# A change to a kernel

A Trainium2 kernel in raw Bass. Each change is traced through the code before it is run; then its result is given, and at the end why.

## The inputs

From the reference program:

~~~python
kernel_name = 'mk_recurrent_d1_jaxref_r8_3ba1ff'
~~~

The reference program's inputs, by name, type and shape:

~~~text
L0_attn_hidden_states: float32 [16, 256, 128]
L0_attn_w_dec_attn: float32 [128, 128]
L0_attn_w_out: float32 [128, 256]
L0_attn_b_out: float32 [128]
L0_ffn_wqkv: float32 [2, 128, 1536]
L0_ffn_q_scale: float32 [2, 64]
L0_ffn_k_scale: float32 [2, 64]
L0_ffn_wo: float32 [2, 512, 128]
L0_ffn_ln_g: float32 [2, 128]
L0_ffn_ln_b: float32 [2, 128]
L0_ffn_w1: float32 [2, 128, 682]
L0_ffn_b1: float32 [2, 682]
L0_ffn_w2: float32 [2, 341, 128]
L0_ffn_b2: float32 [2, 128]
~~~

## The kernel

This version passes the check below. Parts that the changes do not touch are left out, as marked.

~~~python
import numpy as np
import concourse.bass as bass
from concourse import mybir
from contextlib import ExitStack
F32 = mybir.dt.float32
BF16 = mybir.dt.bfloat16
ALU = mybir.AluOpType
ACT = mybir.ActivationFunctionType
AXX = mybir.AxisListType.X
P = 128
BATCH = 16
SEQ = 256
TPS = SEQ // P
NT = BATCH * TPS
D = 128
HALF = D // 2
LAYERS = 2
HEADS = 8
DH = 64
# ... lines 20 to 22 left out
HID = int(D * 4 * 2 / 3)
HC = 114
NHC = 3
HSIZE = [HC, HC, HID - 2 * HC]
EPS = 1e-5
MASKED = -(2.0 ** 126)
QK_SCALE = 8.0
def program(nc, x, w_dec, w_outT, b_out, wqkv, qk_scale, wo, ln_gb, w1, b1, w2, b2,
            rope, masks, identity, out):
    with ExitStack() as ctx:
        def sb(name, shape, dt=F32):
            return ctx.enter_context(nc.sbuf_tensor(name, shape, dt))
        def sem(name):
            return ctx.enter_context(nc.semaphore(name))
        x_in = sb("x_in", [P, NT, D])
        x_res = sb("x_res", [P, NT, D])
        s_all = sb("s_all", [P, NT, D])
        h_shift = sb("h_shift", [P, NT, HALF])
        ident = sb("ident", [P, P])
        ident_bf = sb("ident_bf", [P, P], BF16)
        mask_f32 = sb("mask_f32", [P, 2 * 4 * P + 3 * P])
        mask_sb = sb("mask_sb", [P, 2 * 4 * P + 3 * P], BF16)
        win_mask = [mask_sb[:, t * 4 * P:(t + 1) * 4 * P] for t in range(TPS)]
        dec_mask = mask_sb[:, 8 * P:11 * P]
        rope_sb = sb("rope_sb", [P, 4, TPS, DH])
        rope_l = sb("rope_l", [P, 4, TPS, DH])
        qk_scale_sb = sb("qk_scale_sb", [P, LAYERS, 4, DH])
        w_dec_sb = sb("w_dec_sb", [P, D])
        w_out_sb = sb("w_out_sb", [P, 2, D])
        b_out_sb = sb("b_out_sb", [P, D])
        wqkv_sb = sb("wqkv_sb", [P, LAYERS, 3 * INNER])
        wo_sb = sb("wo_sb", [P, LAYERS, NCH, D])
# ... lines 55 to 59 left out
        w2_sb = sb("w2_sb", [HC, LAYERS, NHC, D])
        b2_sb = sb("b2_sb", [P, LAYERS, D])
        minus_half = sb("minus_half", [P, 2 * HEADS])
        stats = sb("stats", [P, TPS, 12])
        mean_var = sb("mean_var", [P, TPS, 2])
# ... lines 65 to 71 stand in the diff
        d_rden = sb("d_rden", [P, TPS])
        dp = sb("dp", [P, 3 * P])
        dpT = sb("dpT", [P, 3 * P])
        dctx = sb("dctx", [P, TPS, D])
        dctxT = sb("dctxT", [P, SEQ])
        x_stage = sb("x_stage", [P, TPS, D])
        hT = sb("hT", [P, SEQ + 1])
# ... lines 79 to 90 left out
        kT = sb("kT", [P, NCH, SEQ])
# ... lines 92 to 97 left out
        rden = sb("rden", [P, 2, 4])
        pT = sb("pT", [P, 2, 4 * P])
        o_sb = sb("o_sb", [P, INNER])
        oT = sb("oT", [P, NCH, P])
        hn = sb("hn", [P, TPS, D])
# ... lines 103 to 117 stand in the diff
        rstd_made = sem("rstd_made")
        xn_ready = sem("xn_ready")
        xn_saved = sem("xn_saved")
        xnT_ready = sem("xnT_ready")
# ... lines 122 to 129 stand in the diff
        drden_ready = sem("drden_ready")
        dpT_ready = sem("dpT_ready")
        dpT_copied = sem("dpT_copied")
        dctx_ready = sem("dctx_ready")
        dctx_scaled = sem("dctx_scaled")
        dctxT_ready = sem("dctxT_ready")
        dctxT_copied = sem("dctxT_copied")
        dout_ready = sem("dout_ready")
        tanh_done = sem("tanh_done")
# ... lines 139 to 158 left out
        v_copied = sem("v_copied")
# ... lines 160 to 176 left out
        hnT_ready = sem("hnT_ready")
        hnT_copied = sem("hnT_copied")
        up_ready = sem("up_ready")
        gelu_ready = sem("gelu_ready")
        hid_ready = sem("hid_ready")
# ... lines 182 to 191 stand in the diff
            return buf[:, bass.ds(TPS * s, TPS), :]
        def heads(ap):
            return ap.rearrange("p (h e) -> p h e", e=DH)
        def later(count):
            return not (isinstance(count, int) and count == 0)
        def swapped(ap):
            return ap.rearrange("p (h k e) -> p h k e", k=2, e=DH // 2)[:, :, ::-1, :]
        def table(i, t):
            return rope_l[:, i, t, :].unsqueeze(1).broadcast_to([P, HEADS, DH])
# ... lines 201 to 206 stand in the diff
            turn(-1, 1, {1, 2, 3, 4})
            with engine.Fori(0, BATCH - TPS) as s:
                for t in range(TPS):
                    turn(s, t, {0, 1, 2, 3, 4})
            turn(BATCH - 2, 0, {0, 1, 2, 3})
# ... lines 212 to 224 stand in the diff
            ]
            assert len(loads) == N_CONST
            for dst, src in loads:
                sp.dma_start(dst, src).then_inc(const_loaded, 16)
            with sp.Fori(0, LAYERS) as l:
                sp.wait_ge(seq_done, l * BATCH + BATCH)
                sp.dma_start(w1_sb[:], w1[bass.ds(l, 1)].rearrange("a p f -> (a p) f")).then_inc(w1_loaded, 16)
                with sp.Fori(0, BATCH) as s:
                    m = l * BATCH + s
                    sp.wait_ge(shifted, m * 32 + 32)
                    sp.wait_ge(x_done, m * TPS + TPS)
                    sp.dma_start(h_shift[1:P, bass.ds(TPS * s, TPS), :],
# ... lines 237 to 258 stand in the diff
                    pool.wait_ge(p_ready, 2 * n - 2)
                pool.tensor_tensor(rnorm[:, t, :], ssq_c[:], minus_half[:], ALU.pow).then_inc(rnorm_ready, 1)
            def q_sum(n, first):
                pool.wait_ge(qab_ready, n + 1)
                if not first:
                    pool.wait_ge(qT_ready, n)
                pool.tensor_tensor(qrot[:], qa[:], qb[:], ALU.add).then_inc(qrot_ready, 1)
            def k_sum(n, first):
                pool.wait_ge(kab_ready, n + 1)
                if not first:
                    pool.wait_ge(kT_ready, n)
                pool.tensor_tensor(krot[:], ka[:], kb[:], ALU.add).then_inc(krot_ready, 1)
            with pool.Fori(0, LAYERS) as l:
                n0 = l * NT
                pool.wait_ge(seq_done, l * BATCH + BATCH)
                def turn(s, t, steps):
                    n = n0 + TPS * s + t
                    if 2 in steps:
                        inverse_norms(t, n + 2, first=0 not in steps)
                        k_sum(n + 2, first=1 not in steps)
                    if 3 in steps:
                        q_sum(n + 3, first=2 not in steps)
                pipeline(pool, turn)
                with pool.Fori(0, BATCH) as s:
                    m = l * BATCH + s
                    inverse_std(m + BATCH)
                    pool.wait_ge(hn_ready, m + 1)
# ... lines 286 to 326 stand in the diff
            def token_shift(t, n):
                act.wait_ge(xT_ready, n + 1)
                act.activation(hT[0:HALF, t * P:(t + 1) * P], B[0][0:HALF, 0:P], ACT.Copy)
                act.activation(hT[HALF:P, t * P + 1:(t + 1) * P + 1], B[0][HALF:P, 0:P],
                               ACT.Copy).then_inc(hT_ready, 1)
            def squares(n, i, first):
                if not first:
# ... lines 334 to 336 left out
            def values(t, n, first, vmid_count):
                act.wait_ge(v_ready, n + 1)
                if not first:
# ... lines 340 to 342 left out
                act.activation(v_sb[:, t, :], B[2], ACT.Copy).then_inc(v_copied, 1)
            def q_transposed(n):
                act.wait_ge(qT_ready, n + 1)
                act.activation(qT[:].rearrange("p c n -> p (c n)"), B[6], ACT.Copy).then_inc(qT_copied, 1)
            def k_transposed(t, n):
                act.wait_ge(kT_ready, n + 1)
                act.activation(kT[:, :, t * P:(t + 1) * P], B[5].rearrange("p (c n) -> p c n", c=NCH),
                               ACT.Copy).then_inc(kT_copied, 1)
            def exps(t, n, e):
                act.wait_ge(nbias_ready, 2 * n + e + 1)
                for j in range(4):
                    h = 2 * j + e
                    ins = act.activation(prob[:, e, j * P:(j + 1) * P], B[3 + e][:, j * P:(j + 1) * P], ACT.Exp,
                                         bias=nbias[:, e, j:j + 1], scale=rnorm[:, t, h:h + 1],
                                         accum_out=den[:, e, j:j + 1])
                ins.then_inc(p_ready, 1)
            with act.Fori(0, LAYERS) as l:
                n0 = l * NT
                act.wait_ge(xn_saved, BATCH)
                act.wait_ge(seq_done, l * BATCH + BATCH)
                act.activation(x_stage[:], x_res[:, 0:TPS, :], ACT.Copy).then_inc(x_staged, TPS)
                def turn(s, t, steps):
                    n = n0 + TPS * s + t
                    u = 1 - t
                    if 0 in steps:
                        act.wait_ge(pTo_ready, n + 1)
                        act.activation(pT[:, 1, :], B[2], ACT.Copy).then_inc(pTo_copied, 1)
                    if 1 in steps:
                        exps(u, n + 1, 0)
                    if 3 in steps:
                        token_shift(u, n + 3)
                    if 1 in steps:
                        exps(u, n + 1, 1)
                    if 3 in steps:
                        squares(n + 3, 0, first=2 not in steps)
                    if 0 in steps:
                        act.wait_ge(oT_ready, n + 1)
                        act.activation(oT[:].rearrange("p c n -> p (c n)"), B[5], ACT.Copy).then_inc(oT_copied, 1)
                    if 3 in steps:
                        squares(n + 3, 1, first=2 not in steps)
                    if 2 in steps:
                        q_transposed(n + 2)
                        values(t, n + 2, first=0 not in steps, vmid_count=l * BATCH + s + 1)
                        k_transposed(t, n + 2)
                    if 4 in steps:
                        stage(s + 2, t, n + 4)
                pipeline(act, turn)
                def gelus(m):
                    for j in range(NHC):
                        act.wait_ge(up_ready, m * NHC + j + 1)
                        H = HSIZE[j]
                        act.activation(gl[0:H, j, :], B[j][0:H, SEQ:2 * SEQ], ACT.Gelu,
                                       bias=b1_l[0:H, NHC + j:NHC + j + 1]).then_inc(gelu_ready, 1)
                gelus(l * BATCH)
                with act.Fori(1, BATCH) as s:
# ... lines 398 to 419 stand in the diff
                for t in range(TPS):
                    ins = dve.bn_aggr(mean_var[:, t, :], stats[:, t, 0:6])
# ... lines 422 to 482 stand in the diff
                    dve.wait_ge(rnorm_ready, n)
                dve.tensor_reduce(ssq[:], sq[:], AXX, ALU.add).then_inc(ssq_summed, 1)
                dve.wait_ge(ssq_summed, n + 1)
                dve.tensor_scalar(ssq_c[:], ssq[:], 1e-24, None, ALU.max).then_inc(ssq_ready, 1)
            def rope_q(t, n, first):
                dve.wait_ge(sq_ready, 2 * n + 1)
                if not first:
                    dve.wait_ge(qrot_ready, n)
                dve.tensor_tensor(heads(qa[:]), heads(B[0]), table(0, t), ALU.mult)
                dve.tensor_tensor(qb[:].rearrange("p (h k e) -> p h k e", k=2, e=DH // 2), swapped(B[0]),
                                  table2(1, t), ALU.mult).then_inc(qab_ready, 1)
            def normed_k(t, n):
                dve.wait_ge(rnorm_ready, n + 1)
                dve.wait_ge(k_ready, n + 1)
                dve.tensor_tensor(heads(khat[:]), heads(B[1]),
                                  rnorm[:, t, HEADS:2 * HEADS].unsqueeze(2).broadcast_to([P, HEADS, DH]),
                                  ALU.mult).then_inc(khat_ready, 1)
            def rope_k(t, n, first):
                dve.wait_ge(khat_ready, n + 1)
                if not first:
                    dve.wait_ge(krot_ready, n)
                dve.tensor_tensor(heads(ka[:]), heads(khat[:]), table(2, t), ALU.mult)
                dve.tensor_tensor(kb[:].rearrange("p (h k e) -> p h k e", k=2, e=DH // 2), swapped(khat[:]),
                                  table2(3, t), ALU.mult).then_inc(kab_ready, 1)
            def middle_values(n):
                dve.wait_ge(v_copied, n + 1)
                dve.tensor_copy(v_mid[0:WIN, :], v_sb[0:WIN, 1, :])
                dve.tensor_copy(v_mid[WIN:P, :], v_sb[WIN:P, 0, :]).then_inc(vmid_ready, 1)
            def maxima(t, n, e):
# ... lines 512 to 515 left out
                dve.scalar_tensor_tensor(out=nbias[:, e, :], in0=smax[:, e, :], scalar=-1.0,
                                         in1=rnorm[:, t, e:HEADS:2], op0=ALU.mult,
                                         op1=ALU.mult).then_inc(nbias_ready, 1)
            with dve.Fori(0, LAYERS) as l:
                n0 = l * NT
                dve.wait_ge(seq_done, l * BATCH + BATCH)
                for i in range(4):
                    dve.tensor_tensor(rope_l[:, i], rope_sb[:, i],
                                            qk_scale_sb[:, bass.ds(l, 1), i, :].broadcast_to([P, TPS, DH]), ALU.mult)
# ... lines 525 to 527 left out
                def turn(s, t, steps):
                    n = n0 + TPS * s + t
                    u = 1 - t
                    if 0 in steps:
                        dve.wait_ge(p_ready, 2 * n + 2)
                        dve.reciprocal(rden[:], den[:]).then_inc(rden_ready, 1)
                        dve.wait_ge(pTe_ready, n + 1)
                        dve.tensor_copy(pT[:, 0, :], B[6]).then_inc(pTe_copied, 1)
                    if 1 in steps:
                        if t == 0:
                            middle_values(n + 1)
                        maxima(u, n + 1, 0)
                    if 2 in steps:
                        normed_k(t, n + 2)
                    if 1 in steps:
                        maxima(u, n + 1, 1)
                    if 0 in steps:
                        dve.wait_ge(rden_ready, n + 1)
                        dve.wait_ge(o_ready, n + 1)
                        dve.tensor_tensor(o_sb[:].rearrange("p (j e d) -> p j e d", e=2, d=DH),
                                          B[7].rearrange("p (j e d) -> p j e d", e=2, d=DH),
                                          rden[:].rearrange("p e j -> p j e").unsqueeze(3).broadcast_to([P, 4, 2, DH]),
                                          ALU.mult).then_inc(o_scaled, 1)
                    if 2 in steps:
                        rope_k(t, n + 2, first=1 not in steps)
                    if 3 in steps:
                        rope_q(u, n + 3, first=2 not in steps)
                        sums(n + 3, first=2 not in steps)
                    if 0 in steps:
                        dve.wait_ge(y_ready, n + 1)
                        xt = tile(x_res, TPS * s + t)
                        dve.tensor_tensor(xt, B[7][:, 0:D], xt, ALU.add).then_inc(x_done, 1)
                pipeline(dve, turn)
                def norm(s, m):
                    dve.wait_ge(shifted, 32 * m + 64)
                    dve.wait_ge(x_done, TPS * m + TPS)
                    for t in range(TPS):
                        dve.bn_stats(stats[:, t, 0:6], x_res[:, bass.ds(TPS * s + t, 1), 0:HALF].rearrange("p a d -> p (a d)"))
# ... lines 566 to 571 left out
                    dve.tensor_scalar(var_eps[:], mean_var[:, :, 1], EPS, None, ALU.add).then_inc(var_made, 1)
                def norm_apply(s, m, first=False):
                    dve.wait_ge(rstd_made, BATCH + m + 1)
                    if not first:
                        dve.wait_ge(hnT_ready, m)
                    for t in range(TPS):
                        norm_scale(hn[:, t, 0:HALF],
                                   x_res[:, bass.ds(TPS * s + t, 1), 0:HALF].rearrange("p a d -> p (a d)"), t)
                        norm_scale(hn[:, t, HALF:D], tile(h_shift, TPS * s + t), t, hn_ready if t == TPS - 1 else None)
                def normed(m):
                    dve.wait_ge(hnT_ready, m + 1)
                    dve.tensor_scalar(hnT[:], B[6][:, 0:SEQ], ln_l[:, 0:1], ln_l[:, 1:2], ALU.mult,
                                      ALU.add).then_inc(hnT_copied, 1)
                def hidden(m):
                    for j in range(NHC):
                        H = HSIZE[j]
                        dve.wait_ge(gelu_ready, m * NHC + j + 1)
                        dve.scalar_tensor_tensor(out=hidT[0:H, j, :], in0=B[j][0:H, 0:SEQ],
                                                 scalar=b1_l[0:H, j:j + 1],
                                                 in1=gl[0:H, j, :], op0=ALU.add, op1=ALU.mult).then_inc(hid_ready, 1)
                def added(s, m):
                    dve.wait_ge(b2_added, m + 1)
                    dve.wait_ge(down_ready, m + 1)
                    xp = pair(x_res, s)
                    dve.tensor_tensor(xp, psum[:, 3:5, 0:D], xp, ALU.add).then_inc(seq_done, 1)
                norm(0, l * BATCH)
                norm_apply(0, l * BATCH, first=True)
                norm(1, l * BATCH + 1)
                normed(l * BATCH)
                def turn(s, ahead):
                    m = l * BATCH + s
                    if ahead > 0:
                        norm_apply(s + 1, m + 1)
                    hidden(m)
                    if ahead > 0:
                        normed(m + 1)
                    if ahead > 1:
                        norm(s + 2, m + 2)
                    added(s, m)
                with dve.Fori(0, BATCH - 2) as s:
# ... lines 612 to 694 stand in the diff
                    pe.wait_ge(qab_ready, n)
                    pe.wait_ge(sq_ready, 2 * n - 1)
                pe.transpose(B[0][:, 0:P], x_stage[:, t, :], ident[:]).then_inc(xT_ready, 1)
            def project(l, t, i, ready):
# ... lines 699 to 701 left out
            def transpose4(bank, src, inc):
                for c in range(4):
                    ins = pe.transpose(bank[:, c * P:(c + 1) * P], src[:, c * P:(c + 1) * P], ident[:])
                ins.then_inc(inc, 1)
            def scores(t, n, e):
# ... lines 707 to 710 left out
                pe.matmul(S, ident_bf[:], win_mask[t], start=True, stop=False, skip_group_check=True)
                for j in range(4):
                    o = slice(j * P, (j + 1) * P)
                    if t == 0:
                        ins = pe.matmul(S[:, o], qT[r, j, :], kT[r, j, 0:P], start=False, stop=j == 3,
                                        skip_group_check=True)
                    else:
                        pe.matmul(S[0:WIN, o].rearrange("p (w k) -> p w k", w=2), qT[r, j, 0:WIN],
                                  kT[r, j, :].rearrange("p (w k) -> p w k", k=WIN)[:, 2:0:-1, :], start=False,
                                  stop=j == 3, skip_group_check=True)
                        ins = pe.matmul(S[WIN:P, o], qT[r, j, WIN:P], kT[r, j, P:2 * P], start=False, stop=j == 3,
                                        skip_group_check=True)
                ins.then_inc(s_ready, 1)
            def apply_values(t, n, s_count):
                pe.wait_ge(v_copied, n + 1)
# ... lines 726 to 736 left out
            def output(l, n):
                pe.wait_ge(oT_copied, n + 1)
                for c in range(NCH):
                    ins = pe.matmul(B[7][:, 0:D], oT[:, c, :],
# ... lines 741 to 743 left out
            with pe.Fori(0, LAYERS) as l:
                n0 = l * NT
                pe.wait_ge(seq_done, l * BATCH + BATCH)
                def turn(s, t, steps):
                    n = n0 + TPS * s + t
                    u = 1 - t
# ... lines 750 to 758 stand in the diff
                        scores(u, n + 1, 0)
                    if 2 in steps:
                        if 0 in steps:
                            pe.wait_ge(pTo_copied, n + 1)
                        elif 1 in steps:
                            pe.wait_ge(v_copied, n + 2)
                        project(l, t, 2, v_ready)
                    if 3 in steps:
                        x_transpose(u, n + 3, first=2 not in steps)
                    if 1 in steps:
                        scores(u, n + 1, 1)
                    if 0 in steps:
                        apply_values(t, n, l * BATCH + s + 1)
                    if 3 in steps:
                        pe.wait_ge(hT_ready, n + 4)
                        project(l, u, 0, q_ready)
                    if 0 in steps:
                        pe.wait_ge(o_scaled, n + 1)
                        transpose4(B[5], o_sb, oT_ready)
                    if 3 in steps:
                        if 2 in steps:
                            pe.wait_ge(khat_ready, n + 3)
                        project(l, u, 1, k_ready)
                    if 2 in steps:
                        pe.wait_ge(qrot_ready, n + 3)
                        transpose4(B[6], qrot, qT_ready)
                    if 0 in steps:
                        output(l, n)
                    if 2 in steps:
                        pe.wait_ge(krot_ready, n + 3)
                        transpose4(B[5], krot, kT_ready)
                pipeline(pe, turn)
                def hn_transpose(m):
                    pe.wait_ge(hn_ready, m + 1)
                    for t in range(TPS):
                        ins = pe.transpose(B[6][:, t * P:(t + 1) * P], hn[:, t, :], ident[:])
                    ins.then_inc(hnT_ready, 1)
                def up(m):
                    pe.wait_ge(hnT_copied, m + 1)
                    for j in range(NHC):
                        H = HSIZE[j]
                        pe.matmul(B[j][0:H, SEQ:2 * SEQ], w1_sb[:, HID + j * HC:HID + j * HC + H], hnT[:], start=True,
                                  stop=True)
                        pe.matmul(B[j][0:H, 0:SEQ], w1_sb[:, j * HC:j * HC + H], hnT[:], start=True,
                                  stop=True).then_inc(up_ready, 1)
                def down(m):
                    pe.wait_ge(seq_done, BATCH + m)
                    for j in range(NHC):
                        H = HSIZE[j]
                        pe.wait_ge(hid_ready, m * NHC + j + 1)
                        for t in range(TPS):
                            ins = pe.matmul(B[3 + t][:, 0:D], hidT[0:H, j, t * P:(t + 1) * P],
# ... lines 811 to 814 left out
                pe.wait_ge(x_done, n0 + NT)
# ... lines 816 to 822 left out
def constants():
    a, b = np.arange(WIN)[:, None], np.arange(WIN)[None, :]
    causal, band, none = b <= a, b >= a, np.zeros((WIN, WIN), bool)
    first = np.block([[causal, none], [band, causal]])
# ... lines 827 to 831 left out
    masks = np.where(seen, 0.0, MASKED).astype(np.float32)
# ... lines 833 to 844 left out
    rope = tables.reshape(4, TPS, P, DH).transpose(2, 0, 1, 3)
    return (np.ascontiguousarray(rope, dtype=np.float32), np.ascontiguousarray(masks),
            np.eye(P, dtype=np.float32))
def kernel(**inputs):
# ... lines 849 to 856 left out
    rope, masks, identity = constants()
# ... lines 858 to 881 left out
~~~

## The check

Each version is built for the chip and then run in the instruction-level simulator with its race detector on. The run must end, and the outputs must be finite and agree with the reference within bounds. A version can fail by a data race, a semaphore race, a deadlock, NaN or inf, wrong values, a read of memory that it has not written, or a refusal by the build. The simulator fills memory that was never written with NaN and refuses most reads of bytes that still belong to an earlier tile.

## Change 1, to the kernel above

~~~diff
--- before.py
+++ after.py
@@ -65,7 +65,7 @@
         var_eps = sb("var_eps", [P, TPS])
         rstd = sb("rstd", [P, TPS])
         xn = sb("xn", [P, TPS, D])
-        xnT = sb("xnT", [P, SEQ])
+        xnT = sb("xnT", [P, 2, SEQ])
         dq = sb("dq", [P, SEQ])
         d_nmax = sb("d_nmax", [P, TPS])
         d_den = sb("d_den", [P, TPS])
@@ -103,15 +103,16 @@
         hnT = sb("hnT", [P, SEQ])
         gl = sb("gl", [HC, NHC, SEQ])
         hidT = sb("hidT", [HC, NHC, SEQ])
-        gate = sb("gate", [P, 2, 4 * D])
-        fin = sb("fin", [P, 2, 4 * D])
+        gate = sb("gate", [P, NT // 4, 4 * D])
         psum = ctx.enter_context(nc.psum_tensor("psum", [P, 8, 512], F32))
         B = [psum[:, i, :] for i in range(8)]
         seq_done = sem("seq_done")
-        x_loaded = sem("x_loaded")
+        x_loaded = [sem(f"x_loaded{i}") for i in range(3)]
+        dec_loaded = sem("dec_loaded")
         const_loaded = sem("const_loaded")
         w1_loaded = sem("w1_loaded")
-        const_made = sem("const_made")
+        half_made = sem("half_made")
+        masks_made = sem("masks_made")
         shifted = sem("shifted")
         aggregated = sem("aggregated")
         var_made = sem("var_made")
@@ -122,8 +123,6 @@
         xnT_copied = sem("xnT_copied")
         dq_ready = sem("dq_ready")
         dq_copied = sem("dq_copied")
-        u_ready = sem("u_ready")
-        u_saved = sem("u_saved")
         ds_ready = sem("ds_ready")
         dmax_ready = sem("dmax_ready")
         dp_ready = sem("dp_ready")
@@ -182,10 +181,13 @@
         b2_added = sem("b2_added")
         down_ready = sem("down_ready")
         silu_ready = sem("silu_ready")
-        gated = sem("gated")
-        fin_ready = sem("fin_ready")
-        stored = [sem(f"stored{i}") for i in range(2)]
-        N_CONST = 15
+        pool_done = sem("pool_done")
+        dve_done = sem("dve_done")
+        stored = sem("stored")
+        N_DEC = 5
+        N_CONST = 11
+        CHUNKS = [(0, 1), (1, 4), (4, BATCH)]
+        DVE_CHUNKS = [0, 1, 3, 4, 6, 7]
         def tile(buf, n):
             return buf[:, bass.ds(n, 1), :].rearrange("p a d -> p (a d)")
         def pair(buf, s):
@@ -201,6 +203,16 @@
         def table2(i, t):
             return rope_l[:, i, t, :].rearrange("p (k e) -> p k e", k=2).unsqueeze(1).broadcast_to(
                 [P, HEADS, 2, DH // 2])
+        def dec_pipeline(engine, turn):
+            def peeled(s):
+                turn(s, s % 2, {k for k in range(-1, 5) if 0 <= s + k < BATCH})
+            for s in range(-4, 2):
+                peeled(s)
+            with engine.Fori(1, BATCH // 2 - 2) as i:
+                for parity in range(2):
+                    turn(2 * i + parity, parity, {-1, 0, 1, 2, 3, 4})
+            for s in range(BATCH - 4, BATCH + 1):
+                peeled(s)
         def pipeline(engine, turn):
             turn(-2, 1, {3})
             turn(-1, 0, {2, 3, 4})
@@ -212,13 +224,34 @@
             turn(BATCH - 2, 1, {0, 1, 2})
             turn(BATCH - 1, 0, {0, 1})
             turn(BATCH - 1, 1, {0})
+        def four(buf, c):
+            return buf[:, 4 * c:4 * c + 4, :].rearrange("p n d -> p (n d)")
+        def final(engine, chunks, done):
+            engine.wait_ge(tanh_done, BATCH)
+            for c, before in zip(chunks + [None], [None] + chunks):
+                if c is not None:
+                    engine.wait_ge(silu_ready, c + 1)
+                    engine.tensor_tensor(gate[:, c, :], gate[:, c, :], four(s_all, c), ALU.mult)
+                if before is not None:
+                    engine.tensor_tensor(gate[:, before, :], gate[:, before, :], four(x_in, before),
+                                         ALU.add).then_inc(done, 1)
         block = ctx.enter_context(nc.Block())
         @block.sync
         def _(sp):
-            sp.dma_start(x_in[:], x.rearrange("(n p) d -> p n d", p=P)).then_inc(x_loaded, 16)
+            def load_x(i):
+                a, b = CHUNKS[i]
+                sp.dma_start(x_in[:, a * TPS:b * TPS, :],
+                             x.rearrange("(n p) d -> p n d", p=P)[:, a * TPS:b * TPS, :]).then_inc(x_loaded[i], 16)
+            load_x(0)
+            dec_loads = [(ident[:], identity), (w_dec_sb[:], w_dec), (mask_f32[:, 8 * P:], masks[:, 8 * P:]),
+                         (w_out_sb[:], w_outT), (b_out_sb[:], b_out.partition_broadcast(P))]
+            assert len(dec_loads) == N_DEC
+            for dst, src in dec_loads:
+                sp.dma_start(dst, src).then_inc(dec_loaded, 16)
+            load_x(1)
+            load_x(2)
             loads = [
-                (ident[:], identity), (mask_f32[:], masks), (rope_sb[:], rope), (w_dec_sb[:], w_dec),
-                (w_out_sb[:], w_outT), (b_out_sb[:], b_out.partition_broadcast(P)),
+                (mask_f32[:, 0:8 * P], masks[:, 0:8 * P]), (rope_sb[:], rope),
                 (qk_scale_sb[:], qk_scale.partition_broadcast(P)),
                 (wqkv_sb[:, 0, :], wqkv[0]), (wqkv_sb[:, 1, :], wqkv[1]), (wo_sb[:, 0], wo[0]), (wo_sb[:, 1], wo[1]),
                 (ln_sb[:], ln_gb), (b1_sb[:], b1), (w2_sb[:], w2), (b2_sb[:], b2.partition_broadcast(P)),
@@ -237,22 +270,31 @@
                                  x_res[0:P - 1, bass.ds(TPS * s, TPS), HALF:D]).then_inc(shifted, 16)
                     sp.dma_start(h_shift[0:1, bass.ds(TPS * s + 1, 1), :],
                                  x_res[P - 1:P, bass.ds(TPS * s, 1), HALF:D]).then_inc(shifted, 16)
+            by_dve = by_pool = 0
             for c in range(NT // 4):
-                sp.wait_ge(fin_ready, c + 1)
+                if c in DVE_CHUNKS:
+                    by_dve += 1
+                    sp.wait_ge(dve_done, by_dve)
+                else:
+                    by_pool += 1
+                    sp.wait_ge(pool_done, by_pool)
                 sp.dma_start(out.rearrange("(n p) d -> p n d", p=P)[:, 4 * c:4 * c + 4, :],
-                             fin[:, c % 2, :].rearrange("p (n d) -> p n d", n=4)).then_inc(stored[c % 2], 16)
-            for i in range(2):
-                sp.wait_ge(stored[i], 16 * (NT // 8))
+                             gate[:, c, :].rearrange("p (n d) -> p n d", n=4)).then_inc(stored, 16)
+            sp.wait_ge(stored, 16 * (NT // 4))
         @block.gpsimd
         def _(pool):
-            pool.wait_ge(const_made, 3)
+            pool.wait_ge(half_made, 1)
             def inverse_std(i):
                 pool.wait_ge(var_made, i + 1)
                 pool.tensor_tensor(rstd[:], var_eps[:], minus_half[:, 0:TPS], ALU.pow).then_inc(rstd_made, 1)
-            with pool.Fori(0, BATCH) as s:
-                inverse_std(s)
-                pool.wait_ge(xn_ready, s + 1)
-                pool.tensor_copy(pair(x_res, s), xn[:]).then_inc(xn_saved, 1)
+            def dec_turn(s, parity, steps):
+                if 3 in steps:
+                    pool.wait_ge(xn_ready, s + 4)
+                    pool.tensor_copy(pair(x_res, s + 3), xn[:]).then_inc(xn_saved, 1)
+                if 4 in steps:
+                    inverse_std(s + 4)
+            dec_pipeline(pool, dec_turn)
+            pool.wait_ge(const_loaded, 16 * N_CONST)
             def inverse_norms(t, n, first):
                 pool.wait_ge(ssq_ready, n + 1)
                 if not first:
@@ -286,41 +328,38 @@
                     pool.tensor_tensor(pair(x_res, s), pair(x_res, s),
                                        b2_sb[:, bass.ds(l, 1), :].broadcast_to([P, TPS, D]),
                                        ALU.add).then_inc(b2_added, 1)
-            for c in range(NT // 4):
-                g = gate[:, c % 2, :]
-                pool.wait_ge(tanh_done, BATCH)
-                pool.wait_ge(silu_ready, c + 1)
-                pool.tensor_tensor(g, g, s_all[:, 4 * c:4 * c + 4, :].rearrange("p n d -> p (n d)"),
-                                   ALU.mult).then_inc(gated, 1)
+            final(pool, [c for c in range(NT // 4) if c not in DVE_CHUNKS], pool_done)
         @block.scalar
         def _(act):
+            act.wait_ge(dec_loaded, 16 * N_DEC)
+            act.activation(mask_sb[:, 8 * P:], mask_f32[:, 8 * P:], ACT.Copy)
+            act.activation(ident_bf[:], ident[:], ACT.Copy).then_inc(masks_made, 1)
+            def dec_turn(s, parity, steps):
+                if 2 in steps:
+                    act.wait_ge(xnT_ready, s + 3)
+                    act.activation(xnT[:, parity, :], B[0][:, 0:SEQ], ACT.Copy).then_inc(xnT_copied, 1)
+                if 0 in steps:
+                    act.wait_ge(dpT_ready, s + 1)
+                    act.activation(dpT[:], B[3][:, 0:3 * P], ACT.Copy).then_inc(dpT_copied, 1)
+                if -1 in steps:
+                    act.wait_ge(seq_done, s)
+                    act.activation(pair(s_all, s - 1), pair(s_all, s - 1), ACT.Tanh).then_inc(tanh_done, 1)
+                if 1 in steps:
+                    act.wait_ge(dmax_ready, s + 2)
+                    for t in range(TPS):
+                        a, b = t * P, t * P + (t + 1) * P
+                        ins = act.activation(dp[:, a:b], B[2][:, a:b], ACT.Exp, bias=d_nmax[:, t:t + 1],
+                                             accum_out=d_den[:, t:t + 1])
+                    ins.then_inc(dp_ready, 1)
+                if 2 in steps:
+                    act.wait_ge(dq_ready, s + 3)
+                    act.activation(dq[:], B[1][:, 0:SEQ], ACT.Copy).then_inc(dq_copied, 1)
+                if 0 in steps:
+                    act.wait_ge(dctxT_ready, s + 1)
+                    act.activation(dctxT[:], B[5][:, 0:SEQ], ACT.Copy).then_inc(dctxT_copied, 1)
+            dec_pipeline(act, dec_turn)
             act.wait_ge(const_loaded, 16 * N_CONST)
-            act.activation(mask_sb[:], mask_f32[:], ACT.Copy)
-            act.activation(ident_bf[:], ident[:], ACT.Copy).then_inc(const_made, 1)
-            def dec_transposed(s):
-                act.wait_ge(xnT_ready, s + 1)
-                act.activation(xnT[:], B[0][:, 0:SEQ], ACT.Copy).then_inc(xnT_copied, 1)
-                act.wait_ge(dq_ready, s + 1)
-                act.activation(dq[:], B[1][:, 0:SEQ], ACT.Copy).then_inc(dq_copied, 1)
-            def dec_exp(s):
-                act.wait_ge(dmax_ready, s + 1)
-                for t in range(TPS):
-                    a, b = t * P, t * P + (t + 1) * P
-                    ins = act.activation(dp[:, a:b], B[2][:, a:b], ACT.Exp, bias=d_nmax[:, t:t + 1],
-                                         accum_out=d_den[:, t:t + 1])
-                ins.then_inc(dp_ready, 1)
-            def dec_rest(s):
-                act.wait_ge(dctxT_ready, s + 1)
-                act.activation(dctxT[:], B[5][:, 0:SEQ], ACT.Copy).then_inc(dctxT_copied, 1)
-                act.wait_ge(seq_done, s + 1)
-                act.activation(pair(s_all, s), pair(s_all, s), ACT.Tanh).then_inc(tanh_done, 1)
-            dec_transposed(0)
-            with act.Fori(0, BATCH - 1) as s:
-                dec_exp(s)
-                dec_transposed(s + 1)
-                dec_rest(s)
-            dec_exp(BATCH - 1)
-            dec_rest(BATCH - 1)
+            act.activation(mask_sb[:, 0:8 * P], mask_f32[:, 0:8 * P], ACT.Copy).then_inc(masks_made, 1)
             def stage(s, t, n):
                 act.wait_ge(xT_ready, n - TPS + 1)
                 act.activation(x_stage[:, t, :], tile(x_res, TPS * s + t), ACT.Copy).then_inc(x_staged, 1)
@@ -398,22 +437,21 @@
                     gelus(l * BATCH + s)
             act.wait_ge(seq_done, (LAYERS + 1) * BATCH)
             for c in range(NT // 4):
-                if c >= 2:
-                    act.wait_ge(fin_ready, c - 1)
-                act.activation(gate[:, c % 2, :], x_res[:, 4 * c:4 * c + 4, :].rearrange("p n d -> p (n d)"),
+                act.activation(gate[:, c, :], x_res[:, 4 * c:4 * c + 4, :].rearrange("p n d -> p (n d)"),
                                ACT.Silu).then_inc(silu_ready, 1)
         @block.vector
         def _(dve):
             dve.memset(hT[HALF:P, 0:1], 0.0)
+            dve.memset(minus_half[:], -0.5).then_inc(half_made, 1)
             dve.memset(h_shift[0:1, :, :], 0.0).then_inc(shifted, 32)
-            dve.memset(minus_half[:], -0.5).then_inc(const_made, 2)
-            dve.wait_ge(x_loaded, 16)
-            dve.wait_ge(const_loaded, 16 * N_CONST)
             def norm_scale(dst, src, t, inc=None):
                 ins = dve.tensor_scalar(dst, src, mean_var[:, t, 0:1], rstd[:, t:t + 1], ALU.subtract, ALU.mult)
                 if inc is not None:
                     ins.then_inc(inc, 1)
             def dec_stats(s):
+                for i, (begin, _) in enumerate(CHUNKS):
+                    if isinstance(s, int) and s == begin:
+                        dve.wait_ge(x_loaded[i], 16)
                 for t in range(TPS):
                     ins = dve.bn_stats(stats[:, t, 0:6], tile(x_in, TPS * s + t))
                 dve.drain()
@@ -422,61 +460,48 @@
                 ins.then_inc(aggregated, 1)
                 dve.wait_ge(aggregated, s + 1)
                 dve.tensor_scalar(var_eps[:], mean_var[:, :, 1], EPS, None, ALU.add).then_inc(var_made, 1)
-            def dec_norm(s):
+            def dec_norm(s, first):
                 dve.wait_ge(rstd_made, s + 1)
-                if later(s):
+                if not first:
                     dve.wait_ge(xnT_ready, s)
                     dve.wait_ge(xn_saved, s)
                 norm_scale(xn[:, 0, :], tile(x_in, TPS * s), 0)
                 norm_scale(xn[:, 1, :], tile(x_in, TPS * s + 1), 1, xn_ready)
-            def dec_saves(s):
-                dve.wait_ge(u_ready, s + 1)
-                dve.tensor_tensor(pair(s_all, s), B[6][:, 0:SEQ].rearrange("p (t d) -> p t d", t=TPS),
-                                  b_out_sb[:].unsqueeze(1).broadcast_to([P, TPS, D]), ALU.add).then_inc(u_saved, 1)
             def dec_max(s):
                 dve.wait_ge(ds_ready, s + 1)
                 for t in range(TPS):
                     a, b = t * P, t * P + (t + 1) * P
                     ins = dve.tensor_reduce(d_nmax[:, t:t + 1], B[2][:, a:b], AXX, ALU.max, negate=True)
                 ins.then_inc(dmax_ready, 1)
-            def dec_rest(s, ahead):
-                dve.wait_ge(dp_ready, s + 1)
-                dve.reciprocal(d_rden[:], d_den[:]).then_inc(drden_ready, 1)
-                dve.wait_ge(dpT_ready, s + 1)
-                dve.tensor_copy(dpT[:], B[3][:, 0:3 * P]).then_inc(dpT_copied, 1)
-                dve.wait_ge(drden_ready, s + 1)
-                dve.wait_ge(dctx_ready, s + 1)
-                for t in range(TPS):
-                    ins = dve.tensor_scalar(dctx[:, t, :], B[4][:, t * D:(t + 1) * D], d_rden[:, t:t + 1], None,
-                                            ALU.mult)
-                ins.then_inc(dctx_scaled, 1)
-                if ahead:
-                    dec_saves(s + 1)
-            def dec_out(s):
-                dve.wait_ge(u_saved, s + 1)
-                dve.wait_ge(dout_ready, s + 1)
-                dve.tensor_tensor(pair(s_all, s), B[7][:, 0:SEQ].rearrange("p (t d) -> p t d", t=TPS), pair(s_all, s),
-                                  ALU.add).then_inc(seq_done, 1)
-            dec_stats(0)
-            dec_norm(0)
-            dec_stats(1)
-            dec_saves(0)
-            dec_max(0)
-            dec_norm(1)
-            dec_stats(2)
-            def dec_turn(s, ahead):
-                dec_rest(s, ahead)
-                if ahead:
+            def dec_turn(s, parity, steps):
+                if 0 in steps:
+                    if -1 in steps:
+                        dve.wait_ge(dctx_scaled, s)
+                    dve.wait_ge(dp_ready, s + 1)
+                    dve.reciprocal(d_rden[:], d_den[:]).then_inc(drden_ready, 1)
+                if -1 in steps:
+                    if 4 in steps and isinstance(s, int):
+                        dve.wait_ge(dec_loaded, 16 * N_DEC)
+                    dve.wait_ge(dout_ready, s)
+                    dve.tensor_tensor(pair(s_all, s - 1),
+                                      B[7 - parity][:, 0:SEQ].rearrange("p (t d) -> p t d", t=TPS),
+                                      b_out_sb[:].unsqueeze(1).broadcast_to([P, TPS, D]),
+                                      ALU.add).then_inc(seq_done, 1)
+                if 1 in steps:
                     dec_max(s + 1)
-                dec_out(s)
-                if ahead > 1:
-                    dec_norm(s + 2)
-                if ahead > 2:
-                    dec_stats(s + 3)
-            with dve.Fori(0, BATCH - 3) as s:
-                dec_turn(s, 3)
-            for s in range(BATCH - 3, BATCH):
-                dec_turn(s, BATCH - 1 - s)
+                if 0 in steps:
+                    dve.wait_ge(drden_ready, s + 1)
+                    dve.wait_ge(dctx_ready, s + 1)
+                    for t in range(TPS):
+                        ins = dve.tensor_scalar(dctx[:, t, :], B[4][:, t * D:(t + 1) * D], d_rden[:, t:t + 1], None,
+                                                ALU.mult)
+                    ins.then_inc(dctx_scaled, 1)
+                if 3 in steps:
+                    dec_norm(s + 3, first=2 not in steps)
+                if 4 in steps:
+                    dec_stats(s + 4)
+            dec_pipeline(dve, dec_turn)
+            dve.wait_ge(const_loaded, 16 * N_CONST)
             def sums(n, first):
                 dve.wait_ge(sq_ready, 2 * n + 2)
                 if not first:
@@ -612,83 +637,62 @@
                     turn(s, 2)
                 turn(BATCH - 2, 1)
                 turn(BATCH - 1, 0)
-            for c in range(NT // 4):
-                dve.wait_ge(gated, c + 1)
-                if c >= 2:
-                    dve.wait_ge(stored[c % 2], 16 * (c // 2))
-                dve.tensor_tensor(fin[:, c % 2, :], gate[:, c % 2, :],
-                                  x_in[:, 4 * c:4 * c + 4, :].rearrange("p n d -> p (n d)"),
-                                  ALU.add).then_inc(fin_ready, 1)
+            final(dve, DVE_CHUNKS, dve_done)
         @block.tensor
         def _(pe):
+            pe.wait_ge(dec_loaded, 16 * N_DEC)
+            def dec_turn(s, parity, steps):
+                if 2 in steps:
+                    pe.wait_ge(xn_ready, s + 3)
+                    for t in range(TPS):
+                        ins = pe.transpose(B[0][:, t * P:(t + 1) * P], xn[:, t, :], ident[:])
+                    ins.then_inc(xnT_ready, 1)
+                if 0 in steps:
+                    pe.wait_ge(dp_ready, s + 1)
+                    for c in range(3):
+                        ins = pe.transpose(B[3][:, c * P:(c + 1) * P], dp[:, c * P:(c + 1) * P], ident[:])
+                    ins.then_inc(dpT_ready, 1)
+                if -1 in steps:
+                    pe.wait_ge(dctxT_copied, s)
+                    for t in range(TPS):
+                        ins = pe.matmul(B[7 - parity][:, t * D:(t + 1) * D], dctxT[:, t * P:(t + 1) * P],
+                                        w_out_sb[:, 1, :], start=False, stop=True, skip_group_check=True)
+                    ins.then_inc(dout_ready, 1)
+                if 1 in steps:
+                    if 0 not in steps:
+                        pe.wait_ge(masks_made, 1)
+                    pe.wait_ge(dq_copied, s + 2)
+                    pe.matmul(B[2][:, 0:3 * P], ident_bf[:], dec_mask, start=True, stop=False, skip_group_check=True)
+                    for t in range(TPS):
+                        a, b = t * P, t * P + (t + 1) * P
+                        ins = pe.matmul(B[2][:, a:b], dq[:, t * P:(t + 1) * P], xnT[:, 1 - parity, 0:(t + 1) * P],
+                                        start=False, stop=t == TPS - 1, skip_group_check=True)
+                    ins.then_inc(ds_ready, 1)
+                if 0 in steps:
+                    pe.wait_ge(dpT_copied, s + 1)
+                    pe.wait_ge(xn_saved, s + 1)
+                    pe.matmul(B[4][:, 0:D], dpT[:, 0:P], tile(x_res, TPS * s), start=True, stop=True)
+                    pe.matmul(B[4][:, D:2 * D], dpT[:, P:2 * P], tile(x_res, TPS * s), start=True, stop=False)
+                    pe.matmul(B[4][:, D:2 * D], dpT[:, 2 * P:3 * P], tile(x_res, TPS * s + 1), start=False,
+                              stop=True).then_inc(dctx_ready, 1)
+                if 2 in steps:
+                    pe.wait_ge(xnT_copied, s + 3)
+                    pe.matmul(B[1][:, 0:SEQ], w_dec_sb[:], xnT[:, parity, :], start=True,
+                              stop=True).then_inc(dq_ready, 1)
+                if 1 in steps:
+                    if -1 in steps:
+                        pe.wait_ge(seq_done, s)
+                    for t in range(TPS):
+                        pe.matmul(B[7 - parity][:, t * D:(t + 1) * D], xnT[:, 1 - parity, t * P:(t + 1) * P],
+                                  w_out_sb[:, 0, :], start=True, stop=False, skip_group_check=True)
+                if 0 in steps:
+                    pe.wait_ge(dctx_scaled, s + 1)
+                    for t in range(TPS):
+                        ins = pe.transpose(B[5][:, t * P:(t + 1) * P], dctx[:, t, :], ident[:])
+                    ins.then_inc(dctxT_ready, 1)
+            dec_pipeline(pe, dec_turn)
             pe.wait_ge(const_loaded, 16 * N_CONST)
-            pe.wait_ge(const_made, 3)
-            def dec_transpose(s):
-                pe.wait_ge(xn_ready, s + 1)
-                for t in range(TPS):
-                    ins = pe.transpose(B[0][:, t * P:(t + 1) * P], xn[:, t, :], ident[:])
-                ins.then_inc(xnT_ready, 1)
-            def dec_project(s):
-                pe.wait_ge(xnT_copied, s + 1)
-                pe.matmul(B[1][:, 0:SEQ], w_dec_sb[:], xnT[:], start=True, stop=True).then_inc(dq_ready, 1)
-                if later(s):
-                    pe.wait_ge(u_saved, s)
-                for t in range(TPS):
-                    ins = pe.matmul(B[6][:, t * D:(t + 1) * D], xnT[:, t * P:(t + 1) * P], w_out_sb[:, 0, :],
-                                    start=True, stop=True)
-                ins.then_inc(u_ready, 1)
-            def dec_scores(s):
-                pe.wait_ge(dq_copied, s + 1)
-                if later(s):
-                    pe.wait_ge(dp_ready, s)
-                pe.matmul(B[2][:, 0:3 * P], ident_bf[:], dec_mask, start=True, stop=False, skip_group_check=True)
-                for t in range(TPS):
-                    a, b = t * P, t * P + (t + 1) * P
-                    ins = pe.matmul(B[2][:, a:b], dq[:, t * P:(t + 1) * P], xnT[:, 0:(t + 1) * P], start=False,
-                                    stop=t == TPS - 1, skip_group_check=True)
-                ins.then_inc(ds_ready, 1)
-            def dec_p_transpose(s):
-                pe.wait_ge(dp_ready, s + 1)
-                for c in range(3):
-                    ins = pe.transpose(B[3][:, c * P:(c + 1) * P], dp[:, c * P:(c + 1) * P], ident[:])
-                ins.then_inc(dpT_ready, 1)
-            def dec_context(s):
-                pe.wait_ge(dpT_copied, s + 1)
-                pe.wait_ge(xn_saved, s + 1)
-                pe.matmul(B[4][:, 0:D], dpT[:, 0:P], tile(x_res, TPS * s), start=True, stop=True)
-                pe.matmul(B[4][:, D:2 * D], dpT[:, P:2 * P], tile(x_res, TPS * s), start=True, stop=False)
-                pe.matmul(B[4][:, D:2 * D], dpT[:, 2 * P:3 * P], tile(x_res, TPS * s + 1), start=False,
-                          stop=True).then_inc(dctx_ready, 1)
-            def dec_c_transpose(s):
-                pe.wait_ge(dctx_scaled, s + 1)
-                for t in range(TPS):
-                    ins = pe.transpose(B[5][:, t * P:(t + 1) * P], dctx[:, t, :], ident[:])
-                ins.then_inc(dctxT_ready, 1)
-            def dec_output(s):
-                pe.wait_ge(dctxT_copied, s + 1)
-                if later(s):
-                    pe.wait_ge(seq_done, s)
-                for t in range(TPS):
-                    ins = pe.matmul(B[7][:, t * D:(t + 1) * D], dctxT[:, t * P:(t + 1) * P], w_out_sb[:, 1, :],
-                                    start=True, stop=True)
-                ins.then_inc(dout_ready, 1)
-            dec_transpose(0)
-            dec_project(0)
-            dec_scores(0)
-            def dec_turn(s, last):
-                if not last:
-                    dec_transpose(s + 1)
-                dec_p_transpose(s)
-                if not last:
-                    dec_project(s + 1)
-                dec_context(s)
-                if not last:
-                    dec_scores(s + 1)
-                dec_c_transpose(s)
-                dec_output(s)
-            with pe.Fori(0, BATCH - 1) as s:
-                dec_turn(s, False)
-            dec_turn(BATCH - 1, True)
+            pe.wait_ge(masks_made, 2)
             def x_transpose(t, n, first):
                 pe.wait_ge(x_staged, n + 1)
                 if not first:
@@ -750,9 +754,10 @@
                     if 0 in steps:
                         if 1 in steps:
                             pe.wait_ge(qT_copied, n + 2)
-                            pe.wait_ge(v_copied, n + 2)
                         pe.wait_ge(p_ready, 2 * n + 1)
                         transpose4(B[6], prob[:, 0, :], pTe_ready)
+                        if 1 in steps:
+                            pe.wait_ge(v_copied, n + 2)
                         pe.wait_ge(p_ready, 2 * n + 2)
                         transpose4(B[2], prob[:, 1, :], pTo_ready)
                     if 1 in steps:
~~~

### Trace

1. The diff, hunk by hunk.
 - `xnT` becomes `[P, 2, SEQ]`. `gate` becomes `[P, NT // 4, 4 * D]`, and `fin` goes.
 - Semaphores: `x_loaded` becomes a list of 3. `dec_loaded`, `half_made`, `masks_made`, `pool_done`, `dve_done` and a single `stored` are new. `const_made`, `u_ready`, `u_saved`, `gated`, `fin_ready` go. `N_DEC = 5`, `N_CONST = 11`.
 - `dec_pipeline` and `final` are new.
 - sync: loads are split and stores come from `gate`.
 - gpsimd, scalar, vector, tensor: the decoder becomes a pipeline with steps -1 to 4. Bank B[6]/B[7] alternates by `7 - parity`, and `w_out` products now accumulate in PSUM instead of being saved by DVE.
 - ACT takes the `dpT` copy from DVE.
 - PE main loop: the `v_copied` wait moves behind the first `transpose4`.

2. Space and counts. `gate` grows from 4 KiB to 16 KiB per partition, `fin` frees 4 KiB, and `xnT` adds 1 KiB, so growth is 9 KiB. The printed large buffers (`x_in`, `x_res`, `s_all` at 16 KiB each, `wqkv_sb` 12 KiB, `h_shift` 8 KiB) leave ample room, though some allocations are left out. `dec_loads` has 5 entries. `loads` has mask, rope, qk_scale, two wqkv, two wo, ln, b1, w2, b2, which is 11. Both constants agree, and every wait on them is for the full sum.

3. Trips of `dec_pipeline`. Peeled s=-4 gives {4}, -3 {3,4}, -2 {2,3,4}, -1 {1..4}, 0 {0..4}, 1 {-1..4}. The Fori runs i=1..5, so s=2..11. Then 12 gives {-1..3}, 13 {-1..2}, 14 {-1,0,1}, 15 {-1,0}, 16 {-1}. Each step covers items 0 to 15 once.

4. Input chunks. Is x read before it lands? `dec_stats` item 0 waits `x_loaded[0]` at s=-4, item 1 waits `x_loaded[1]` at s=-3, and item 4 waits `x_loaded[2]` at s=0. All are Python ints, and chunks end at 1, 4, 16. `b_out_sb` is first read at s=1, where `4 in steps and isinstance(s, int)` makes DVE wait `dec_loaded`. Closed.

5. Masks. ACT waits `dec_loaded`, then copies columns 8P onward and `ident`, raising `masks_made` to 1. PE waits for 1 at s=-1, because 0 is not in {1..4}, before `dec_mask` is read. The window masks come later, and `pe.wait_ge(masks_made, 2)` covers them. `minus_half` is covered by `half_made`, and the pool tensors used later by `const_loaded`.

6. `xnT` slots. At turn s ACT writes slot parity(s) for item s+2. Its last readers were the item-s scores and `w_out` products at PE turn s-1, slot `1 - parity(s-1)`. ACT waits `xnT_ready >= s+3`, raised by PE after those matmuls, and matmuls complete in program order according to the Trainium skill's tensor-engine page. No race here.

7. The other decoder buffers at a middle turn, s=5.
 - B[0]: `xnT_copied >= 7` was waited in turn 4.
 - B[1]: `dq_copied >= 7` stands in step 1 before the item-7 projection.
 - B[2]: `dp_ready >= 6` precedes the item-6 scores.
 - B[3]: `dpT_copied >= 5` was waited in turn 4.
 - B[4]: `dctx_scaled >= 5` was waited in turn 4.
 - B[5]: `dctxT_copied >= 5` is waited in step -1.
 - `dq` is overwritten only after `dq_ready >= 8`, behind the scores on PE.
 - `d_den` is rewritten after `dmax_ready >= 7`, behind the reciprocal on DVE.
 - `d_rden` is rewritten after `dctx_scaled >= 5`.

8. Is there a cycle at s=5? PE needs `xn_ready >= 8` (DVE turn 4), `dp_ready >= 6` (ACT turn 4) and `dctxT_copied >= 5` (ACT turn 4). Then `dpT_copied >= 6` comes from ACT's second item, `seq_done >= 5` from DVE after `dout_ready >= 5`, and `dctx_scaled >= 6` from DVE after `ds_ready >= 7`, which PE has already raised. ACT's `dq_ready >= 8` is raised before PE waits for `dctx_scaled`. Pool needs `xn_ready >= 9` from DVE turn 5, and DVE there needs only `rstd_made >= 9` and `xn_saved >= 8`, from pool turn 4. It advances; the tail drops steps consistently.

9. Banks B[6]/B[7]. Item k gets its first product at turn k-1 and its second at turn k+1, and both turns have one parity, hence one bank. Item 0 uses turns -1 and 1, bank 6; item 1 uses turns 0 and 2, bank 7. Reuse is held by `pe.wait_ge(seq_done, s)` after DVE's read. The bank choice and ordering close.

10. Do the two products really add? The first pass is, for t = 0 and 1, `pe.matmul(B[7 - parity][:, t * D:(t + 1) * D], ..., start=True, stop=False, skip_group_check=True)`, and the second pass is `start=False` over the same columns. For item 0 in bank 6:
 - t=0 with start clears the bank's bits, writes columns 0:128 and sets their bits.
 - t=1 with start clears the written-bits of the whole 2 KiB bank across all four quadrants again, columns 0:128 included, then sets 128:256 only. The Trainium skill's PSUM page states this zero region for `first_mm` and says no error is raised.
 - At turn 1, t=0 with `start=False` finds clear bits in 0:128 and overwrites: `xn @ w_out[0]` is lost. t=1 finds set bits and adds.
 
 No later instruction restores the product; the old `dec_saves` copy is gone. `skip_group_check=True` silences the group check on this pattern. By contrast B[2] uses one start over all 384 columns, and B[4] opens its second group only after the first is complete. So in every item `s_all` for the first 128 tokens lacks half of the output projection: finite and wrong.

11. `final`. DVE runs mult 0, mult 1, add 0, mult 3, add 1, ..., mult 7, add 6, add 7. The add reads `gate` bytes that its own engine wrote, with no semaphore. The vector page measures that one intervening DVE op removes the stale read, and one always intervenes. Pool runs mult 2, mult 5, add 2, add 5, on each core's own partitions. Whether the race detector wants a semaphore here is not settled by the printed lines; this remains a lesser risk of a race report. Stores wait `dve_done` 1..6 and `pool_done` 1..2 in matching order, and `stored` is waited at the full 128.

12. Moved `v_copied` wait. B[6] is guarded by `qT_copied >= n+2`, and B[2], which ACT's values read, is still guarded before `transpose4(B[2], ...)`. Closed.

13. Weighing. The lost product in columns 0:128 of B[6]/B[7] is certain on every schedule. `s_all` goes through tanh and multiplies the gated output, so the error reaches `out` plainly. The unsignalled in-place `gate` chain is only possible trouble. The forecast is a run that ends with finite outputs disagreeing with the reference.

Verdict before the run: it gives wrong values (chance of passing: 6 in 100).

### Result

The version failed with a data race.

~~~text
RaceCondition: Single-core race (core 0)
READ(gate) without proper synchronization with prior op WRITE(gate) which is DVE instruction #1760, but this READ is only synchronized with DVE instructions through #1759.
Prior Instruction I-1763 : DVE TensorTensor wait:S[silu_ready]>=1 out=[dt.float32@gate_set:[[4096, 128], [1, 512]]] in=[dt.float32@gate_set:[[4096, 128], [1, 512]], dt.float32@s_all_set:[[4096, 128], [1, 512]]] op=AluOpType.mult 
Current Instruction I-1766 : DVE TensorTensor out=[dt.float32@gate_set:[[4096, 128], [1, 512]]] in=[dt.float32@gate_set:[[4096, 128], [1, 512]], dt.float32@x_in_set:[[4096, 128], [1, 512]]] op=AluOpType.add  update:S[dve_done]++1
~~~

## Trying a fix

Step 11 left this pair open. I-1763, waiting for silu_ready >= 1, is DVE's product for chunk 0; I-1766, raising dve_done, adds x_in to that chunk. The message counts the write as DVE instruction #1760 and the read as synchronized only through #1759. The new final puts the product of chunk 1 between them, but the product raises nothing, so issue order alone joins write and read. Pool's calls have the same gap. Each product must raise a semaphore that its add awaits; doing this inside final serves both engines and keeps the interleaving. Step 10's separate fault would show next: the second start=True in each w_out_sb[:, 0, :] pair clears the first half's written-bits. Only t=0 may start.

~~~diff
--- before.py
+++ after.py
@@ -182,4 +182,6 @@
         down_ready = sem("down_ready")
         silu_ready = sem("silu_ready")
+        pool_gated = sem("pool_gated")
+        dve_gated = sem("dve_gated")
         pool_done = sem("pool_done")
         dve_done = sem("dve_done")
@@ -227,11 +229,12 @@
         def four(buf, c):
             return buf[:, 4 * c:4 * c + 4, :].rearrange("p n d -> p (n d)")
-        def final(engine, chunks, done):
+        def final(engine, chunks, gated, done):
             engine.wait_ge(tanh_done, BATCH)
-            for c, before in zip(chunks + [None], [None] + chunks):
+            for i, (c, before) in enumerate(zip(chunks + [None], [None] + chunks)):
                 if c is not None:
                     engine.wait_ge(silu_ready, c + 1)
-                    engine.tensor_tensor(gate[:, c, :], gate[:, c, :], four(s_all, c), ALU.mult)
+                    engine.tensor_tensor(gate[:, c, :], gate[:, c, :], four(s_all, c), ALU.mult).then_inc(gated, 1)
                 if before is not None:
+                    engine.wait_ge(gated, i)
                     engine.tensor_tensor(gate[:, before, :], gate[:, before, :], four(x_in, before),
                                          ALU.add).then_inc(done, 1)
@@ -329,5 +332,5 @@
                                        b2_sb[:, bass.ds(l, 1), :].broadcast_to([P, TPS, D]),
                                        ALU.add).then_inc(b2_added, 1)
-            final(pool, [c for c in range(NT // 4) if c not in DVE_CHUNKS], pool_done)
+            final(pool, [c for c in range(NT // 4) if c not in DVE_CHUNKS], pool_gated, pool_done)
         @block.scalar
         def _(act):
@@ -638,5 +641,5 @@
                 turn(BATCH - 2, 1)
                 turn(BATCH - 1, 0)
-            final(dve, DVE_CHUNKS, dve_done)
+            final(dve, DVE_CHUNKS, dve_gated, dve_done)
         @block.tensor
         def _(pe):
@@ -685,5 +688,5 @@
                     for t in range(TPS):
                         pe.matmul(B[7 - parity][:, t * D:(t + 1) * D], xnT[:, 1 - parity, t * P:(t + 1) * P],
-                                  w_out_sb[:, 0, :], start=True, stop=False, skip_group_check=True)
+                                  w_out_sb[:, 0, :], start=t == 0, stop=False, skip_group_check=True)
                 if 0 in steps:
                     pe.wait_ge(dctx_scaled, s + 1)
~~~

The add in iteration i waits for i products, including its own chunk's; DVE ends at 6 and Pool at 2, so no wait exceeds its supply. Later increments follow the counted ones on the same engine. With start only at t=0, the t=1 product overwrites cleared bits and both halves later accumulate. Two semaphores are added and five names had gone. The remaining risks are the left-out lines and the output comparison, which the race had hidden; a pass is likely. Chance of passing: 88 in 100.

The patched version passed the check.

The pass bears out that the wait on `dve_gated` removes the reported race, which was DVE's; no message named Pool's chain. The patched version was not run on a chip. No run tests `start=t == 0` or the Pool wait alone, so that step 10's fault "would show next" is unproven. The patch cures the race, giving up only an add issued before its product completes.

## Why change 1 failed

The race detector does not take a DVE read as ordered after a DVE write by queue order or by an intervening op, as the message shows. It needs the write's completion to be waited for, or a drain, such as the `dve.drain()` between `bn_stats` and `bn_aggr`. Before the change Pool's product raised `gated` and DVE waited for it before the add.

For the chip, the Trainium skill's vector page says DRAIN does not make a same-engine read-after-write safe, but measured that one intervening DVE op removes the stale read. One intervenes here, so that measurement gives no sign of a stale read, but it did not run this pair of ops, and it says nothing of Pool. The page also reports that AWS's compiler treats such a read as needing a semaphore.

The trace in hindsight. Step 11 went wrong. It found the exact chain, "with no semaphore", then called the detector's view "not settled by the printed lines" and leaned on the intervening op, a chip measurement. The kept DVE code shows the discipline: `dve.reciprocal(rden[:], den[:]).then_inc(rden_ready, 1)` is followed by a `pT` copy and other ops, yet `dve.wait_ge(rden_ready, n + 1)` stands before the use. Step 13 then ranked a missing order below wrong values.

Step 8 says DVE needs "only" `rstd_made >= 9` and `xn_saved >= 8`; `dec_norm` also waits `xnT_ready >= 8`. PE raises that early in turn 5, so no cycle follows.

Step 10 named a second fault, the repeated `start=True` clearing bits of columns 0:128. By the PSUM page it is real and would harm a chip. No run shows it alone; the patched version has `start=t == 0`.

To carry over. When a change moves a producer and its consumer onto one engine in raw Bass, check that the producer's completion is still ordered before the consumer, even with another op between them. A wait on a semaphore raised by the producer, or by a later instruction that completes after it, does this; so does a drain. An order that a chip measurement makes look unneeded can still be one that the race detector requires.
